# A change to a kernel

A Trainium2 kernel in raw Bass. Each change is traced through the code before it is run; then its result is given, and at the end why.

## The inputs

From the reference program:

~~~python
kernel_name = 'mk_xattn_ffn_d2_seqx_r4_875f87'
~~~

The reference program's inputs, by name, type and shape:

~~~text
x: float32 [8, 256, 256]
ctx_1024: float32 [8, 256, 256]
mask_BxSxS2_bf0: bool [8, 256, 256]
L0_xattn_Wq: float32 [256, 256]
L0_xattn_Wk: float32 [256, 256]
L0_xattn_Wv: float32 [256, 256]
L0_xattn_Wout: float32 [256, 256]
L0_xattn_b_out: float32 [256]
L0_ffn_Wg: float32 [256, 16]
L0_ffn_bg: float32 [16]
L0_ffn_bias: float32 [16]
L0_ffn_W1: float32 [16, 256, 512]
L0_ffn_b1: float32 [16, 512]
L0_ffn_W2: float32 [16, 512, 256]
L0_ffn_b2: float32 [16, 256]
L1_xattn_Wq: float32 [256, 256]
L1_xattn_bq: float32 [256]
L1_xattn_Wk: float32 [256, 256]
L1_xattn_bk: float32 [256]
L1_xattn_Wv: float32 [256, 256]
L1_xattn_bv: float32 [256]
L1_xattn_Wo: float32 [256, 256]
L1_xattn_bo: float32 [256]
L1_ffn_ln_g: float32 [256]
L1_ffn_ln_b: float32 [256]
L1_ffn_Wr: float32 [256, 7]
L1_ffn_W1: float32 [7, 256, 1024]
L1_ffn_W3: float32 [7, 256, 1024]
L1_ffn_W2: float32 [7, 1024, 256]
L1_ffn_W1s: float32 [256, 1024]
L1_ffn_W3s: float32 [256, 1024]
L1_ffn_W2s: float32 [1024, 256]
~~~

## The kernel

This version passes the check below. Parts that the changes do not touch are left out, as marked.

~~~python
from contextlib import ExitStack, contextmanager
import numpy as np
import concourse.bass as bass
from concourse import mybir
F32 = mybir.dt.float32
F32R = mybir.dt.float32r
BF16 = mybir.dt.bfloat16
I32 = mybir.dt.int32
U32 = mybir.dt.uint32
U8 = mybir.dt.uint8
ALU = mybir.AluOpType
ACT = mybir.ActivationFunctionType
AX = mybir.AxisListType
P = 128
B, S, D = 8, 256, 256
T = B * S
NT = T // P
TPB = S // P
DC = D // P
H = 16
DK = D // H
HPC = P // DK
LN_EPS = 1e-5
PARTS = 3
STACK_Q = (0, 0, 0, 1, 1, 2)
STACK_K = (0, 1, 2, 0, 1, 0)
KS = len(STACK_Q) * DK
G = 4
KT = KS + 2 * G
NG = H // G
ROWS = P // G
MASKED = -1e30
# ... lines 33 to 58 left out
def alloc(nc, ctx):
    def sb(name, shape, dt=F32):
        return ctx.enter_context(nc.sbuf_tensor(name, shape, dt))
    m = {"resting": []}
    m["xres"] = sb("xres", [P, NT, D])
    m["mv"] = sb("mv", [P, NT, 2])
    m["rstd"] = sb("rstd", [P, NT])
    m["ident"] = sb("ident", [P, P])
    m["identb"] = sb("identb", [P, P], BF16)
    m["ones"] = sb("ones", [P, P])
    m["before"] = sb("before", [P, P])
    m["minus"] = sb("minus", [P, G, S], BF16)
    m["gate"] = sb("gate", [P, 2, NT])
    m["slot"] = sb("slot", [P, 2, NT], U32)
# ... lines 73 to 97 stand in the diff
    dve.reciprocal(m["rstd"][:], m["rstd"][:])
    dve.drain()
def rstd_steps_scalar(act, m, var_ready, root_ready):
    act.wait_ge(var_ready, 1)
    act.activation(m["rstd"][:], m["rstd"][:], ACT.Sqrt).then_inc(root_ready, 1)
def primed(eng, *signals):
    for s in signals:
        eng.sem_inc(s, 1)
def done(n):
    return n + 2
def before(n):
    return n + 1
def keys_block(nc, m, W, parts_dram, ctxT, vals, scatter):
    ctx = ExitStack()
    with ctx:
        def sb(name, shape, dt=F32):
            return ctx.enter_context(nc.sbuf_tensor(f"{name}_k", shape, dt))
        signal = ctx.enter_context(signals(nc, m["resting"]))
        def sem(name):
            return signal(f"{name}_k")
# ... lines 118 to 125 left out
        parts = sb("cut", [P, 2, PARTS, DC, S], BF16)
# ... lines 127 to 130 left out
        high_ready, parts_ready, parts_stored, parts_free = sems("high_ready"), sems("parts_ready"), sems("parts_stored"), sems("parts_free")
        slots_filled = sems("slots_filled")
        block = ctx.enter_context(nc.Block())
        weights = 16 * 4
        @block.sync
        def _(sp):
            primed(sp, *parts_free)
            def load_context(i, j):
                sp.wait_ge(v_made[j], before(i))
                sp.dma_start(cst[:, j], ctxT.rearrange("(c p) t -> p c t", p=P)[:, :, bass.ds((2 * i + j) * S, S)]).then_inc(ctx_loaded[j], 16)
# ... lines 141 to 158 left out
        def _(pool):
            rows, to = scatter
            for c in range(2):
                for t in range(NT):
                    if c * NT + t >= 2:
                        pool.wait_ge(slots_filled[t % 2], 16 * ((c * NT + t) // 2))
                    pool.indirect_dma_start(to, bass.IndirectOffsetOnAxis(ap=m["slot"][:, c, t:t + 1], axis=0),
                                            rows[:, t, :], None, bounds_check=to.shape[0] - 1,
                                            oob_is_err=False).then_inc(slots_filled[t % 2], 16)
            for filled in slots_filled:
                pool.wait_ge(filled, 16 * NT)
        @block.vector
        def _(dve):
# ... lines 172 to 188 left out
        def _(act):
            primed(act, *k_taken)
            act.wait_ge(w_loaded, weights)
            with act.Fori(0, B // 2) as i:
                for j in range(2):
                    act.wait_ge(k_made[j], done(i))
                    act.wait_ge(parts_free[j], before(i))
                    for c in range(DC):
                        last = act.activation(full[:, j, c, :], ps[:, KB + j, c * S:(c + 1) * S], ACT.Identity, bias=bk[:, c:c + 1])
                    last.then_inc(k_taken[j], 1)
                    act.drain()
                    act.activation(parts[:, j, 0], full[:, j], ACT.Copy).then_inc(high_ready[j], 1)
        @block.tensor
        def _(pe):
            primed(pe, *k_made, *v_made)
            pe.wait_ge(w_loaded, weights)
            with pe.Fori(0, B // 2) as i:
                for j in range(2):
# ... lines 207 to 213 left out
                    pe.wait_ge(v_taken[j], before(i))
# ... lines 215 to 219 left out
def store_parts(eng, parts_dram, w, n, parts, stored):
    dst = parts_dram[w, bass.ds(n, 1)].rearrange("n a c p s -> p (n a c) s")
    eng.dma_start(dst, parts.rearrange("p a c s -> p (a c) s")).then_inc(stored, 16)
def load_stack(eng, stack, j, parts_dram, w, n, loaded):
    for r, part in enumerate((STACK_Q, STACK_K)[w]):
        src = parts_dram[w, bass.ds(n, 1), part].rearrange("n c (d h) s -> d (n c) (h s)", h=HPC)
        eng.dma_start(stack[r * DK:(r + 1) * DK, j].rearrange("d (c h) s -> d c (h s)", h=HPC), src).then_inc(loaded, 16)
def lead(eng, signal, n):
    eng.sem_inc(signal, n)
def free(u):
# ... lines 230 to 236 stand in the diff
    ctx = ExitStack()
    with ctx:
        def sb(name, shape, dt=F32):
            return ctx.enter_context(nc.sbuf_tensor(f"{name}_{layer}", shape, dt))
        signal = ctx.enter_context(signals(nc, m["resting"]))
        def sem(name):
            return signal(f"{name}_{layer}")
        def sems(name, n=2):
            return [sem(f"{name}{j}") for j in range(n)]
        RING = 2
        wo = sb("wo", [P, DC, D])
        bo = sb("bo", [P, D])
        qs, ks = sb("qs", [KT, 2, H, S], BF16), sb("ks", [KT, 2, H, S], BF16)
        stacks = (qs, ks)
# ... lines 251 to 254 left out
        share = sb("share", [P, 2, TPB, G])
        on = sb("on", [P, 2, TPB, H, DK])
        oT = sb("oT", [P, DC, S])
        stats = sb("stats", [P, TPB, 6])
# ... lines 259 to 271 stand in the diff
        rest = sb("rest", [P, len(KINDS), DC, S])
        parts = sb("cut", [P, 2, len(KINDS), PARTS, DC, S], BF16)
        if ctxT is not None:
# ... lines 275 to 295 stand in the diff
        v_made, v_taken = sem("v_made"), sem("v_taken")
        parts_ready = [sem("q_parts_ready"), sem("k_parts_ready")]
        parts_stored, stacks_loaded = sems("parts_stored"), sems("stacks_loaded")
# ... lines 299 to 301 left out
        scoredT, exped, valued, o_ready = sem("scoredT"), sem("exped"), sem("valued"), sem("o_ready")
        o_turned, normed = sem("o_turned"), sem("normed")
        all_turned, all_taken = sem("all_turned"), sem("all_taken")
# ... lines 305 to 318 stand in the diff
        def keys(qt):
            return (qt + 1) * P if causal else S
        def first_q(kt):
            return kt * P if causal else 0
# ... lines 323 to 332 left out
        def fed(n):
            return not isinstance(n, int) or n + FEED < B
        def normed_ahead(n):
            return not isinstance(n, int) or n + NORM < B
# ... lines 337 to 355 left out
        def xres_tile(n, t):
            return m["xres"][:, bass.ds(n * TPB + t, 1), :].rearrange("p a d -> p (a d)")
        def split(eng, f, w):
            j, at = f % 2, KINDS.index(w)
            whole, r, pt = full[:, j, at], rest[:, at], parts[:, j, at]
            eng.wait_ge(taken[w], f + 1)
            if f >= 2:
                eng.wait_ge(parts_stored[j], 16 * len(KINDS) * (f // 2))
            eng.tensor_copy(pt[:, 0], whole)
            eng.drain()
            eng.tensor_tensor(r, whole, pt[:, 0], ALU.subtract)
            eng.drain()
# ... lines 368 to 408 stand in the diff
                if f >= 2:
# ... lines 410 to 423 stand in the diff
                load_context(0)
                load_matrix(wk, "Wk", wk_loaded)
            load_matrix(wq, "Wq", wq_loaded)
            if biased:
                sp.dma_start(bq[:], W["bq"].rearrange("(c p) -> p c", p=P), allow_slow_non_contiguous=True).then_inc(wq_loaded, 16)
# ... lines 429 to 432 left out
            if causal:
                load_flags(0)
            if ctxT is not None:
# ... lines 436 to 460 stand in the diff
            zero_parts = [buf.rearrange("r d -> (r d)").rearrange("(p f) -> p f", p=P) for buf in fill]
            def clear_rows(n):
                for part in zero_parts:
# ... lines 464 to 481 stand in the diff
                if n >= 2:
                    pool.wait_ge(valued, (n - 1) * NG + 2)
                for t in range(TPB):
                    last = pool.tensor_copy(v[:, n % 2, t, :, 0:DK], vals[:, n * TPB + t])
                last.then_inc(v_ready, 1)
            def join_bias(f):
                pool.wait_ge(h_ready, f + 1)
# ... lines 489 to 534 stand in the diff
        @block.vector
        def _(dve):
# ... lines 537 to 549 stand in the diff
                src = ps[:, unit_bank(at, u), :].rearrange("p (h k) -> p h k", h=heads)[:, :, 0:keys(qt)]
                dve.tensor_reduce(tops_at(at[3])[:, qt, x0:x0 + heads], src, AX.X, ALU.max).then_inc(reduced, 1)
# ... lines 552 to 559 left out
            def normalize(at):
# ... lines 561 to 570 left out
                dve.tensor_tensor(on[:, j, :, g * G:(g + 1) * G, :], by_query(at)[:, :, :, 0:DK],
                                  dst.unsqueeze(3).to_broadcast([P, TPB, G, DK]), ALU.mult).then_inc(normed, 1)
            def residual(n):
                dve.wait_ge(bo_joined, n + 1)
                dve.wait_ge(out_made, n + 1)
                xt = m["xres"][:, bass.ds(n * TPB, TPB), :]
                dve.tensor_tensor(xt, xt, ps[:, XB, :].rearrange("p (t d) -> p t d", t=TPB), ALU.add).then_inc(out_taken, 1)
            def statistics(n, t):
                dve.bn_stats(stats[:, t, :], xres_tile(n, t))
            def aggregate(n):
                dve.drain()
                for t in range(TPB):
# ... lines 583 to 602 stand in the diff
                        if g == 3 and u and not first and u <= TPB:
                            statistics(n - 1, u - 1)
                    if more:
# ... lines 606 to 634 stand in the diff
            batches(dve, batch)
            normalize((B - 1, 1, None, NG - 1))
# ... lines 637 to 641 left out
        @block.scalar
        def _(act):
# ... lines 644 to 653 stand in the diff
                act.wait_ge(h_turned, f + 1)
                if not (isinstance(f, int) and f < 2):
                    act.wait_ge(made[0], f - 1)
                act.activation(hT[:, j].rearrange("p c s -> p (c s)"), ps[:, place(f, OB), :], ACT.Copy).then_inc(hT_ready, 1)
            def take_whole(f, j, w):
                bank, to = place(f, (TB, SB)[w]), full[:, j, KINDS.index(w)]
                act.wait_ge(made[w], f + 1)
                if not (isinstance(f, int) and f < 2):
                    act.wait_ge(parts_ready[w], f - 1)
# ... lines 663 to 668 left out
            def take_values(f):
                act.wait_ge(v_made, f + 1)
                act.activation(vals[:, bass.ds(f * TPB, TPB), :, :],
                               ps[:, place(f, OB), :].rearrange("p (t h d) -> p t h d", t=TPB, h=H), ACT.Copy).then_inc(v_taken, 1)
# ... lines 673 to 694 left out
            def batch(n, j, r, first, last):
                for g in range(NG):
# ... lines 697 to 703 left out
                    for x0 in range(G):
                        slot = g * G + x0
# ... lines 706 to 713 stand in the diff
                if 1 in KINDS:
                    take_whole(f, f, 1)
                for t in range(TPB):
                    norm_rows(f, f, t)
                take_turned(f, f)
# ... lines 719 to 726 stand in the diff
        @block.tensor
        def _(pe):
            lead(pe, valued, 2)
            lead(pe, scoredT, AHEAD)
            def turn_rows(f, j):
                pe.wait_ge(h_ready, f + 1)
# ... lines 733 to 758 left out
            def score(at, u):
                n, j, r, g = at
                qt, x0, heads = UNITS[u]
# ... lines 762 to 765 left out
                pe.wait_ge(reduced, free(group(at) * NU + u))
# ... lines 767 to 775 left out
            def turn_tops(at):
                n, j, r, g = at
                pe.wait_ge(top_ready, ready(group(at)))
                pe.wait_ge(exped, free(n * H + g * G))
                for t in range(TPB):
                    last = pe.matmul(ps[KS:KT, TB, t * P:(t + 1) * P], top_parts[:, g % 2, t].rearrange("p a g -> p (a g)"),
                                     m["identb"][:], start=True, stop=True, tile_position=(0, KS))
                last.then_inc(top_turned, 1)
            def scoreT(at, x0):
                n, j, r, g = at
# ... lines 786 to 791 stand in the diff
                    q0 = first_q(kt)
                    out = ps[:, TB + x0 % RING, col:col + S - q0]
# ... lines 794 to 797 left out
                last.then_inc(scoredT, 1)
            def value(at):
# ... lines 800 to 803 left out
                pe.wait_ge(exped, ready(n * H + g * G + G - 1, RING))
# ... lines 805 to 831 left out
            def feed(n, j, r, slot):
# ... lines 833 to 836 left out
                first = isinstance(n, int) and n == 0
# ... lines 838 to 869 left out
            def batch(n, j, r, first, last):
                for g in range(NG):
# ... lines 872 to 889 left out
                    score_next(3)
# ... lines 891 to 896 stand in the diff
                if ctxT is not None:
# ... lines 898 to 909 left out
            for w in KINDS:
                pe.wait_ge(taken[w], FEED)
# ... lines 912 to 918 stand in the diff
            ended = (B - 1, 1, None, NG - 1)
# ... lines 920 to 925 left out
def route_block(nc, m, layer, E, a, hall, shared=None):
    ctx = ExitStack()
    with ctx:
        def sb(name, shape, dt=F32):
            return ctx.enter_context(nc.sbuf_tensor(f"{name}_r{layer}", shape, dt))
        signal = ctx.enter_context(signals(nc, m["resting"]))
        def sem(name):
            return signal(f"{name}_r{layer}")
# ... lines 934 to 938 left out
        bias = sb("bias", [P, 2, E])
# ... lines 940 to 961 left out
        base = sb("base", [P, E])
# ... lines 963 to 972 left out
        var_ready, root_ready = sem("var_ready"), sem("root_ready")
        h_ready, turned, hT_ready = sems("h_ready"), sems("turned"), sems("hT_ready")
# ... lines 975 to 978 left out
        block = ctx.enter_context(nc.Block())
        loads = 16 * 3
        @block.sync
        def _(sp):
            sp.dma_start(wr[:], a["Wr" if capped else "Wg"].rearrange("(c p) e -> p c e", p=P)).then_inc(w_loaded, 16)
            for x, name in enumerate(("ln_g", "ln_b") if capped else ("bg", "bias")):
                dst = lng if capped else bias
                sp.dma_start(dst[:, x, :], a[name].partition_broadcast(P)).then_inc(w_loaded, 16)
            if shared:
                sw, sw_loaded = shared
                sp.dma_start(sw[:], a["W_1"][0].rearrange("f p n -> p f n")).then_inc(sw_loaded, 16)
        @block.gpsimd
        def _(pool):
# ... lines 992 to 1007 left out
        def _(act):
            primed(act, *hT_ready)
            rstd_steps_scalar(act, m, var_ready, root_ready)
            with act.Fori(0, B // 2) as i:
                for j in range(2):
                    act.wait_ge(turned[j], done(i))
                    act.wait_ge(logits_made[j], before(i))
                    act.activation(hT[:, j].rearrange("p c s -> p (c s)"), ps[:, TB + j, :], ACT.Copy).then_inc(hT_ready[j], 1)
            act.wait_ge(gap_ready, 1)
            act.activation(e2[:], e2[:], ACT.Exp).then_inc(gap_exp, 1)
        @block.tensor
        def _(pe):
# ... lines 1020 to 1066 left out
                        last = dve.tensor_scalar(dst[:, j, t, :], m["xres"][:, bass.ds(n, 1), :].rearrange("p a d -> p (a d)"),
                                                 m["mv"][:, bass.ds(n, 1), 0], m["rstd"][:, bass.ds(n, 1)], ALU.subtract, ALU.mult)
# ... lines 1069 to 1109 left out
            then(dve.tensor_scalar(m["gate"][:, 0], e2[:], 1.0, None, ALU.add))
            then(dve.reciprocal(m["gate"][:, 0], m["gate"][:, 0]))
            then(dve.tensor_tensor(m["gate"][:, 1], m["gate"][:, 0], e2[:], ALU.mult))
# ... lines 1113 to 1130 left out
                dve.tensor_copy(m["slot"][:].rearrange("p c t -> p (c t)"), slotf[:])
# ... lines 1132 to 1143 left out
                dve.tensor_copy(m["slot"][:].rearrange("p c t -> p (c t)"), pos[:])
# ... lines 1145 to 1148 left out
def experts0_block(nc, m, a, xe, ye):
    ctx = ExitStack()
    with ctx:
        def sb(name, shape, dt=F32):
            return ctx.enter_context(nc.sbuf_tensor(f"{name}_e0", shape, dt))
        signal = ctx.enter_context(signals(nc, m["resting"]))
        def sem(name):
            return signal(f"{name}_e0")
        def sems(name, n):
            return [sem(f"{name}{j}") for j in range(n)]
        RING = 4
# ... lines 1160 to 1169 left out
        w_loaded, x_loaded, y_stored = sems("w_loaded", RING), sems("x_loaded", RING), sems("y_stored", RING)
        turned, xT_ready, hid_made, hid_ready = sem("turned"), sem("xT_ready"), sem("hid_made"), sem("hid_ready")
        y_made, y_ready, y_free = sem("y_made"), sem("y_ready"), sem("y_free")
        block = ctx.enter_context(nc.Block())
# ... lines 1174 to 1181 left out
        def _(sp):
            sp.dma_start(b1[:], a["b1"]).then_inc(b_loaded, 16)
            sp.dma_start(b2[:].rearrange("p e d -> p (e d)"), a["b2"].rearrange("e d -> (e d)").partition_broadcast(P)).then_inc(b_loaded, 16)
            with sp.Fori(0, NB0 // RING) as i:
                for j in range(RING):
                    n = RING * i + j
                    e = sp.value_load(m["block_expert"][0:1, bass.ds(n, 1)], min_val=0, max_val=E0 - 1)
                    sp.wait_ge(turned, free(n))
                    sp.dma_start(x[:, j], xe[bass.ds(n * P, P), :]).then_inc(x_loaded[j], 16)
                    sp.wait_ge(y_made, free(n))
                    sp.dma_start(w[:, j], a["W_0"][bass.ds(e, 1)].rearrange("a p f -> p (a f)")).then_inc(w_loaded[j], 16)
# ... lines 1193 to 1195 left out
            def store(i, j):
                n = RING * i + j
                pool.wait_ge(y_ready, ready(n, 2))
                pool.dma_start(ye[bass.ds(n * P, P), :], y[:, j]).then_inc(y_stored[j], 16)
# ... lines 1200 to 1295 left out
def experts1_block(nc, m, a, hall, xe, ye, out, sw, sw_loaded):
    ctx = ExitStack()
    with ctx:
        def sb(name, shape, dt=F32):
            return ctx.enter_context(nc.sbuf_tensor(f"{name}_e1", shape, dt))
        signal = ctx.enter_context(signals(nc, m["resting"]))
        def sem(name):
            return signal(f"{name}_e1")
# ... lines 1304 to 1317 left out
        back = sb("back", [P, NT, 2, D])
# ... lines 1319 to 1325 left out
        x_loaded, x_turned, x_staged = sem("x_loaded"), sem("x_turned"), sem("x_staged")
# ... lines 1327 to 1331 left out
        back_loaded, joined, out_stored = [sems(f"back_loaded{n}_") for n in range(NT // 2)], sem("joined"), sem("out_stored")
        block = ctx.enter_context(nc.Block())
# ... lines 1334 to 1480 left out
        def _(dve):
# ... lines 1482 to 1501 left out
                xt = m["xres"][:, lot.tiles[lo]:lot.tiles[lo] + hi - lo].rearrange("p n d -> p (n d)")
                return dve.tensor_tensor(xt, xt, ps[:, YB + lo // 2:YB + hi // 2].rearrange("p b f -> p (b f)"), ALU.add)
            def routed_join(tiles):
                for c in range(2):
                    for t in tiles:
                        xt = m["xres"][:, t]
                        dve.scalar_tensor_tensor(out=xt, in0=back[:, t, c], scalar=m["gate"][:, c, t:t + 1], in1=xt, op0=ALU.mult, op1=ALU.add)
# ... lines 1509 to 1569 left out
        def _(pe):
# ... lines 1571 to 1585 left out
            def first(lot, u):
# ... lines 1587 to 1630 left out
def two_layers(nc, a, out):
    with ExitStack() as ctx:
        m = alloc(nc, ctx)
        xe0 = nc.dram_tensor("rows0", (ROWS0, D), F32, kind="Internal").ap()
        xe1 = nc.dram_tensor("rows1", (ROWS1, D), F32, kind="Internal").ap()
        ye0 = nc.dram_tensor("done0", (ROWS0, D), F32, kind="Internal").ap()
# ... lines 1637 to 1645 stand in the diff
                keys_block(nc, m, W[1], parts[1], a["ctxT"], vals, (hall, xe0))
            experts0_block(nc, m, a, xe0, ye0)
            attend_block(nc, m, 1, W[1], parts[1], vals, (), ye=ye0)
        with nc.sbuf_tensor("hall_1", [P, NT, D], F32) as hall:
            with nc.sbuf_tensor("sw", [P, FC1, W1C], F32) as sw, signals(nc, m["resting"]) as signal:
                sw_loaded = signal("sw_loaded")
                route_block(nc, m, 1, E1, a, hall, shared=(sw, sw_loaded))
# ... lines 1653 to 1666 stand in the diff
        "bq_1": by_channel(i["L1_xattn_bq"]), "bk_1": by_channel(i["L1_xattn_bk"]), "bv_1": i["L1_xattn_bv"], "bo_1": i["L1_xattn_bo"],
        "Wg": i["L0_ffn_Wg"], "bg": i["L0_ffn_bg"], "bias": i["L0_ffn_bias"],
        "W_0": c(np.concatenate([
# ... lines 1670 to 1689 left out
~~~

## The check

Each version is built for the chip and then run in the instruction-level simulator with its race detector on. The run must end, and the outputs must be finite and agree with the reference within bounds. A version can fail by a data race, a semaphore race, a deadlock, NaN or inf, wrong values, a read of memory that it has not written, or a refusal by the build. The simulator fills memory that was never written with NaN and refuses most reads of bytes that still belong to an earlier tile. The race detector takes semaphore waits and drains, with what follows from them, as order. Queue order serves between TensorE's matmuls and transposes, except in the row-tile case below; on another engine it does not order a compute instruction's write after an earlier compute instruction's read, whatever the distance. It also counts as data races, when nothing orders them, two engines on one PSUM bank and 32-partition quadrant, reads included; two matmuls from different row tiles of one tiling mode into one bank and quadrant; and two Pool instructions in which different Q7 cores both read or both write the same 16 partitions, the cores being counted from each operand's start partition. A wait on an engine's compute instruction covers its earlier compute instructions. Most reads of SBUF or PSUM bytes last written under another tensor's name are refused, padding included.

## Change 1, to the kernel above

~~~diff
--- before.py
+++ after.py
@@ -73,25 +73,6 @@
     m["slot_back"] = sb("slot_back", [P, 2, NT], U32)
     m["block_expert"] = sb("block_expert", [P, NB0], I32)
     return m
-def setup_block(nc, m):
-    with nc.Block() as block:
-        @block.gpsimd
-        def _(pool):
-            pool.memset(m["ident"][:], 0.0)
-            pool.memset(m["ones"][:], 1.0)
-            pool.memset(m["before"][:], 1.0)
-            pool.memset(m["minus"][:], 0.0)
-            pool.drain()
-            pool.affine_select(out=m["ident"][:], in_=m["ident"][:], compare_op=ALU.not_equal, fill=1.0,
-                               base=0, pattern=[[-1, P]], channel_multiplier=1)
-            pool.affine_select(out=m["before"][:], in_=m["before"][:], compare_op=ALU.is_gt, fill=0.0,
-                               base=0, pattern=[[1, P]], channel_multiplier=-1)
-            for part in range(2):
-                pool.drain()
-                pool.affine_select(out=m["minus"][:], in_=m["minus"][:], compare_op=ALU.not_equal, fill=-1.0,
-                                   base=-(KS + part * G), pattern=[[-1, G], [0, S]], channel_multiplier=1)
-            pool.drain()
-            pool.tensor_copy(m["identb"][:], m["ident"][:])
 def rstd_steps_vector(dve, m, var_ready, root_ready):
     dve.tensor_scalar(m["rstd"][:], m["mv"][:, :, 1], LN_EPS, None, ALU.add).then_inc(var_ready, 1)
     dve.wait_ge(root_ready, 1)
@@ -230,7 +211,7 @@
     return u + 1
 def ready(u, n=0):
     return u + 1 + n
-def attend_block(nc, m, layer, W, parts_dram, vals, fill, x=None, ctxT=None, masks=None, ye=None):
+def attend_block(nc, m, layer, W, parts_dram, vals, fill, x=None, ctxT=None, masks=None, ye=None, constants=False):
     causal = masks is not None
     KINDS = (1, 0) if ctxT is not None else (0,)
     biased = "bq" in W
@@ -259,13 +240,13 @@
         mv = sb("mv", [P, TPB, 2])
         wq = sb("wq", [P, DC, D])
         bq = sb("bq", [P, DC])
-        row_stats = sb("row_stats", [P, 2, TPB, 6])
-        mean_var = sb("mean_var", [P, 2, TPB, 2])
-        spread = sb("spread", [P, TPB])
-        bits = sb("bits", [P, TPB])
-        near = sb("near", [P, TPB])
-        rstd = sb("rstd", [P, 2, TPB])
-        offset = sb("offset", [P, 2, TPB])
+        row_stats = sb("row_stats", [P, NT, 6])
+        mean_var = sb("mean_var", [P, NT, 2])
+        spread = sb("spread", [P, NT])
+        bits = sb("bits", [P, NT])
+        near = sb("near", [P, NT])
+        rstd = sb("rstd", [P, NT])
+        offset = sb("offset", [P, NT])
         h = sb("h", [P, 2, TPB, D])
         hT = sb("hT", [P, 2, DC, S])
         full = sb("full", [P, 2, len(KINDS), DC, S])
@@ -275,21 +256,23 @@
             wk, wv = sb("wk", [P, DC, D]), sb("wv", [P, DC, D])
             cst = sb("cst", [P, 2, DC, S])
         if ye is not None:
-            back = sb("back", [P, B, 2, TPB, D])
+            back = sb("back", [P, B, TPB, 2, D])
         if fill:
             zeros = sb("zeros", [P, 2048])
         if causal:
             shut = sb("shut", [P, 2, B, TPB, S], BF16)
-            flags = sb("flags", [P, 2, B, TPB, S], U8)
+            flags = sb("flags", [P, 2, B * TPB * S], U8)
             later = sb("later", [P, 2, TPB, S], BF16)
         ps = ctx.enter_context(nc.psum_tensor(f"att_ps_{layer}", [P, 8, 512], F32))
         SB, TB, OB, MB, XB = 0, 2, 4, 6, 7
         wo_loaded, bo_loaded, bo_joined, zeros_stored = sem("wo_loaded"), sem("bo_loaded"), sem("bo_joined"), sem("zeros_stored")
         wq_loaded, wk_loaded, wv_loaded = sem("wq_loaded"), sem("wk_loaded"), sem("wv_loaded")
         x_loaded, ctx_loaded, flags_loaded = sems("x_loaded", 3), sems("ctx_loaded"), sems("flags_loaded")
-        back_loaded, rows_here = ([sem(f"back_loaded{n}") for n in range(B)] if ye is not None else []), sem("rows_here")
-        shut_ready, keys_set = sem("shut_ready"), sem("keys_set")
+        back_loaded = [sem(f"back_loaded{n}") for n in range(B)] if ye is not None else []
+        rows_here = sem("rows_here")
+        shut_ready, later_ready, keys_set = sem("shut_ready"), sem("later_ready"), sem("keys_set")
         spread_ready, root_ready = sem("spread_ready"), sem("root_ready")
+        ident_ready, minus_ready, identb_ready = sem("ident_ready"), sem("minus_ready"), sem("identb_ready")
         h_ready, h_turned, hT_ready = sem("h_ready"), sem("h_turned"), sem("hT_ready")
         made = [sem("q_made"), sem("k_made")]
         taken = [sem("q_taken"), sem("k_taken")]
@@ -305,14 +288,14 @@
         out_made, out_taken = sem("out_made"), sem("out_taken")
         block = ctx.enter_context(nc.Block())
         AHEAD = 2 * H
-        FEED, NORM, GATHER = 2, 3, 4
+        FEED, NORM = 2, 3
         MAGIC = 0x5F3759DF
         SLOTS = {3: ("rows", 0), 5: ("all", 0), 7: ("q", 0), 8: ("q", 1), 10: ("out", 0), 11: ("out", 1)}
         TAKEN = {4: "rows", 6: "all", 9: "q"}
         if ctxT is not None:
             SLOTS.update({0: ("k", 0), 1: ("k", 1), 13: ("v", 0), 14: ("v", 1)})
             TAKEN.update({2: "k", 15: "v"})
-        H_SLOTS = (12, 13)
+        H_SLOTS = (0, 1)
         UNITS = [(0, 0, 4), (1, 0, 2), (1, 2, 2)] if causal else [(t, x, 2) for t in range(TPB) for x in (0, 2)]
         NU = len(UNITS)
         WIDE = S + P if causal else 2 * S
@@ -368,41 +351,38 @@
             eng.tensor_copy(pt[:, 1], r)
             eng.drain()
             eng.tensor_tensor(pt[:, 2], r, pt[:, 1], ALU.subtract).then_inc(parts_ready[w], 1)
-        def combine(eng, f):
-            for c in range(2):
-                for t in range(TPB):
-                    one = back[:, f, c, t]
-                    eng.tensor_scalar(one, one, m["gate"][:, c, f * TPB + t:f * TPB + t + 1], None, ALU.mult)
+        def masks_of(f):
+            return flags[:].rearrange("p w (b k) -> p w b k", b=B)[:, :, f].rearrange("p w (t k) -> p w t k", t=TPB)
+        def close(eng, f):
+            eng.wait_ge(flags_loaded[f >= FEED], 16 * 2)
+            eng.tensor_scalar(shut[:, :, f], masks_of(f), MASKED, None, ALU.mult)
             eng.drain()
-            xt = m["xres"][:, f * TPB:(f + 1) * TPB]
-            eng.tensor_tensor(back[:, f, 0], back[:, f, 0], back[:, f, 1], ALU.add)
+            eng.tensor_tensor(shut[:, :, f], shut[:, :, f], later[:], ALU.add).then_inc(shut_ready, 1)
+        def root(eng, f, n, waited=False):
+            lo = f * TPB
+            if not isinstance(f, int):
+                def of(ap):
+                    return ap[:, bass.ds(lo, n * TPB)]
+            else:
+                def of(ap):
+                    return ap[:, lo:lo + n * TPB]
+            y, nh, b, a, off = of(rstd), of(spread), of(bits), of(near), of(offset)
+            mean, var = of(mean_var[:, :, 0]), of(mean_var[:, :, 1])
+            eng.tensor_scalar(nh, var, LN_EPS, None, ALU.add)
             eng.drain()
-            return eng.tensor_tensor(xt, xt, back[:, f, 0], ALU.add)
-        def root(eng, f):
-            j = f % 2
-            y = rstd[:, j]
-            eng.wait_ge(spread_ready, f + 1)
-            if f >= 2:
-                eng.wait_ge(h_ready, f - 1)
-            eng.tensor_scalar(spread[:], mean_var[:, j, :, 1], LN_EPS, None, ALU.add)
+            eng.tensor_copy(b, nh.bitcast(I32))
+            eng.tensor_scalar(nh, nh, -0.5, None, ALU.mult)
             eng.drain()
-            eng.tensor_copy(bits[:], spread[:].bitcast(I32))
-            eng.tensor_scalar(spread[:], spread[:], -0.5, None, ALU.mult)
-            eng.drain()
-            eng.tensor_scalar(y.bitcast(I32), bits[:], -0.5, float(MAGIC), ALU.mult, ALU.add)
+            eng.tensor_scalar(y.bitcast(I32), b, -0.5, float(MAGIC), ALU.mult, ALU.add)
             for _ in range(3):
                 eng.drain()
-                eng.tensor_tensor(near[:], y, y, ALU.mult)
+                eng.tensor_tensor(a, y, y, ALU.mult)
                 eng.drain()
-                eng.tensor_tensor(near[:], near[:], spread[:], ALU.mult)
+                eng.tensor_tensor(a, a, nh, ALU.mult)
                 eng.drain()
-                eng.tensor_scalar(near[:], near[:], 1.5, None, ALU.add)
-                eng.drain()
-                eng.tensor_tensor(y, y, near[:], ALU.mult)
+                eng.scalar_tensor_tensor(out=y, in0=a, scalar=1.5, in1=y, op0=ALU.add, op1=ALU.mult)
             eng.drain()
-            eng.tensor_scalar(near[:], mean_var[:, j, :, 0], -1.0, None, ALU.mult)
-            eng.drain()
-            eng.tensor_tensor(offset[:, j], near[:], y, ALU.mult).then_inc(root_ready, 1)
+            return eng.scalar_tensor_tensor(out=off, in0=mean, scalar=-1.0, in1=y, op0=ALU.mult, op1=ALU.mult)
         @block.sync
         def _(sp):
             def load_context(f):
@@ -410,14 +390,14 @@
                     sp.wait_ge(v_made, f - 1)
                 sp.dma_start(cst[:, f % 2], ctxT.rearrange("(c p) t -> p c t", p=P)[:, :, f * S:(f + 1) * S]).then_inc(ctx_loaded[f % 2], 16)
             def load_x(part):
-                tiles = (slice(0, TPB), slice(TPB, 2 * TPB), slice(2 * TPB, NT))[part]
-                sp.dma_start(m["xres"][:, tiles], x.rearrange("(n p) d -> p n d", p=P)[:, tiles]).then_inc(x_loaded[part], 16)
+                tiles = (slice(0, TPB), slice(TPB, NORM * TPB), slice(NORM * TPB, NT))[part]
+                sp.dma_start(m["xres"][:, tiles], x[:, tiles]).then_inc(x_loaded[part], 16)
             def load_matrix(dst, name, loaded):
                 sp.dma_start(dst[:], W[name].rearrange("(c p) n -> p c n", p=P)).then_inc(loaded, 16)
             def load_flags(part):
-                some = (slice(0, FEED), slice(FEED, B))[part]
+                some = (slice(0, FEED * TPB * S), slice(FEED * TPB * S, B * TPB * S))[part]
                 for w in range(2):
-                    sp.dma_start(flags[:, w, some], masks[w].rearrange("b (t p) k -> p b t k", p=P)[:, some]).then_inc(flags_loaded[part], 16)
+                    sp.dma_start(flags[:, w, some], masks[:, w, some]).then_inc(flags_loaded[part], 16)
             if x is not None:
                 load_x(0)
             if ctxT is not None:
@@ -436,25 +416,33 @@
                 load_context(1)
             if 1 not in KINDS:
                 for f in range(FEED):
+                    sp.wait_ge(back_loaded[f], 16 * 2 * TPB)
                     load_stack(sp, ks, f, parts_dram, 1, f, stacks_loaded[f])
+            sp.dma_start(bo[:], W["bo"].partition_broadcast(P)).then_inc(bo_loaded, 16)
+            load_matrix(wo, "Wo", wo_loaded)
+            def store(f, i, w):
+                sp.wait_ge(parts_ready[w], f + 1)
+                store_parts(sp, parts_dram, w, f, parts[:, f % 2, i], parts_stored[f % 2])
+            for f in range(FEED):
+                for i, w in enumerate(KINDS):
+                    store(f, i, w)
+                    sp.wait_ge(parts_stored[f], 16 * (i + 1))
+                    load_stack(sp, stacks[w], f, parts_dram, w, f, stacks_loaded[f])
             if x is not None:
                 load_x(2)
-            sp.dma_start(bo[:], W["bo"].partition_broadcast(P)).then_inc(bo_loaded, 16)
-            load_matrix(wo, "Wo", wo_loaded)
             if causal:
                 load_flags(1)
-            for f in range(B):
+            for f in range(FEED, B):
                 j = f % 2
-                if ctxT is not None and 2 <= f + 1 < B:
-                    load_context(f + 1)
-                if f >= FEED:
-                    sp.wait_ge(scoredT, (f + 1) * H)
-                    if 1 not in KINDS:
-                        load_stack(sp, ks, j, parts_dram, 1, f, stacks_loaded[j])
+                if ctxT is not None:
+                    load_context(f)
                 for i, w in enumerate(KINDS):
-                    sp.wait_ge(parts_ready[w], f + 1)
-                    store_parts(sp, parts_dram, w, f, parts[:, j, i], parts_stored[j])
-                    sp.wait_ge(parts_stored[j], 16 * (len(KINDS) * (f // 2) + i + 1))
+                    store(f, i, w)
+                sp.wait_ge(scoredT, (f + 1) * H)
+                if 1 not in KINDS:
+                    load_stack(sp, ks, j, parts_dram, 1, f, stacks_loaded[j])
+                sp.wait_ge(parts_stored[j], 16 * len(KINDS) * (f // 2 + 1))
+                for w in KINDS:
                     load_stack(sp, stacks[w], j, parts_dram, w, f, stacks_loaded[j])
         @block.gpsimd
         def _(pool):
@@ -464,18 +452,10 @@
                     cols = part.shape[1] // B
                     pool.dma_start(part[:, n * cols:(n + 1) * cols], zeros[:, 0:cols]).then_inc(zeros_stored, 16)
             def gather(f):
-                for c in range(2):
-                    for t in range(TPB):
+                for t in range(TPB):
+                    for c in range(2):
                         at = m["slot_back"][:, c, f * TPB + t:f * TPB + t + 1]
-                        pool.indirect_dma_start(back[:, f, c, t], None, ye, bass.IndirectOffsetOnAxis(ap=at, axis=0)).then_inc(back_loaded[f], 16)
-            def add_rows(f):
-                pool.wait_ge(back_loaded[f], 16 * 2 * TPB)
-                combine(pool, f).then_inc(rows_here, 1)
-            def close(f):
-                pool.wait_ge(flags_loaded[f >= FEED], 32)
-                pool.tensor_scalar(shut[:, :, f], flags[:, :, f], MASKED, None, ALU.mult)
-                pool.drain()
-                pool.tensor_tensor(shut[:, :, f], shut[:, :, f], later[:], ALU.add).then_inc(shut_ready, 1)
+                        pool.indirect_dma_start(back[:, f, t, c], None, ye, bass.IndirectOffsetOnAxis(ap=at, axis=0)).then_inc(back_loaded[f], 16)
             def values(n):
                 if ctxT is not None:
                     pool.wait_ge(v_taken, n + 1)
@@ -489,46 +469,68 @@
                 xt = m["xres"][:, f * TPB:(f + 1) * TPB]
                 pool.tensor_tensor(xt, xt, bo[:].unsqueeze(1).to_broadcast([P, TPB, D]), ALU.add).then_inc(bo_joined, 1)
             if ye is not None:
-                for f in range(GATHER):
+                for f in range(NORM):
                     gather(f)
+            if constants:
+                pool.memset(m["ident"][:], 0.0)
+                pool.drain()
+                pool.affine_select(out=m["ident"][:], in_=m["ident"][:], compare_op=ALU.not_equal, fill=1.0,
+                                   base=0, pattern=[[-1, P]], channel_multiplier=1).then_inc(ident_ready, 1)
+                pool.memset(m["minus"][:], 0.0)
+                for part in range(2):
+                    pool.drain()
+                    last = pool.affine_select(out=m["minus"][:], in_=m["minus"][:], compare_op=ALU.not_equal, fill=-1.0,
+                                              base=-(KS + part * G), pattern=[[-1, G], [0, S]], channel_multiplier=1)
+                last.then_inc(minus_ready, 1)
+                pool.tensor_copy(m["identb"][:], m["ident"][:]).then_inc(identb_ready, 1)
             if causal:
                 pool.memset(later[:], 0.0)
-            pool.memset(v[:], 1.0)
-            pool.drain()
-            if causal:
+                pool.drain()
                 for t in range(TPB):
                     pool.affine_select(out=later[:, 0, t], in_=later[:, 0, t], compare_op=ALU.is_ge, fill=MASKED,
                                        base=t * P, pattern=[[-1, S]], channel_multiplier=1)
-                    pool.affine_select(out=later[:, 1, t], in_=later[:, 1, t], compare_op=ALU.is_ge, fill=MASKED,
-                                       base=-t * P, pattern=[[1, S]], channel_multiplier=-1)
+                    last = pool.affine_select(out=later[:, 1, t], in_=later[:, 1, t], compare_op=ALU.is_ge, fill=MASKED,
+                                              base=-t * P, pattern=[[1, S]], channel_multiplier=-1)
+                last.then_inc(later_ready, 1)
+            pool.memset(v[:], 1.0)
+            if constants:
+                pool.memset(m["ones"][:], 1.0)
+                pool.memset(m["before"][:], 1.0)
                 pool.drain()
-                close(0)
+                pool.affine_select(out=m["before"][:], in_=m["before"][:], compare_op=ALU.is_gt, fill=0.0,
+                                   base=0, pattern=[[1, P]], channel_multiplier=-1)
+            pool.drain()
             values(0)
+            if ye is not None:
+                for f in range(NORM, B):
+                    gather(f)
             if causal:
-                close(1)
+                close(pool, 1)
             pool.wait_ge(bo_loaded, 16)
             join_bias(0)
             join_bias(1)
+            if ye is not None:
+                for loaded in back_loaded:
+                    pool.wait_ge(loaded, 16 * 2 * TPB)
+                pool.sem_inc(rows_here, 1)
             if fill:
                 pool.memset(zeros[:], 0.0)
                 pool.drain()
             for n in range(B):
                 f = n + FEED
-                if ye is not None and normed_ahead(n):
-                    add_rows(n + NORM)
                 if n + 1 < B:
                     values(n + 1)
-                if fed(n) and 1 in KINDS:
-                    split(pool, f, 1)
-                if normed_ahead(n):
-                    root(pool, n + NORM)
+                if fed(n):
+                    if 1 in KINDS:
+                        split(pool, f, 1)
+                    join_bias(f)
+                if normed_ahead(n) and ye is not None:
+                    pool.wait_ge(spread_ready, n + 1)
+                    root(pool, n + NORM, 1).then_inc(root_ready, 1)
                 if fed(n):
                     split(pool, f, 0)
                     if causal:
-                        close(f)
-                    join_bias(f)
-                if ye is not None and n + GATHER < B:
-                    gather(n + GATHER)
+                        close(pool, f)
                 clear_rows(n)
             if fill:
                 pool.wait_ge(zeros_stored, 16 * len(fill) * B)
@@ -537,13 +539,17 @@
             lead(dve, reduced, RING)
             lead(dve, normed, 2)
             lead(dve, out_taken, 1)
-            def moments(f, j, t):
-                dve.bn_stats(row_stats[:, j, t, :], xres_tile(f, t))
-            def averages(f, j):
-                dve.drain()
+            def combine(f, t, c):
+                xt = xres_tile(f, t)
+                dve.scalar_tensor_tensor(out=xt, in0=back[:, bass.ds(f, 1), t, c, :].rearrange("p a d -> p (a d)"),
+                                         scalar=m["gate"][:, c, bass.ds(f * TPB + t, 1)], in1=xt, op0=ALU.mult, op1=ALU.add)
+            def moments(f, t):
+                dve.bn_stats(row_stats[:, bass.ds(f * TPB + t, 1), :].rearrange("p a s -> p (a s)"), xres_tile(f, t))
+            def averages(f):
                 for t in range(TPB):
-                    last = dve.bn_aggr(mean_var[:, j, t, :], row_stats[:, j, t, :])
-                last.then_inc(spread_ready, 1)
+                    last = dve.bn_aggr(mean_var[:, bass.ds(f * TPB + t, 1), :].rearrange("p a s -> p (a s)"),
+                                       row_stats[:, bass.ds(f * TPB + t, 1), :].rearrange("p a s -> p (a s)"))
+                return last
             def reduce(at, u):
                 qt, x0, heads = UNITS[u]
                 dve.wait_ge(scored, ready(group(at) * NU + u))
@@ -583,20 +589,33 @@
                     dve.bn_aggr(mv[:, t, :], stats[:, t, :])
                 dve.drain()
                 dve.tensor_copy(m["mv"][:, bass.ds(n * TPB, TPB), :], mv[:])
+            def set_keys(j):
+                for g in range(NG):
+                    last = dve.tensor_copy(ks[KS:KT, j, g * G:(g + 1) * G, :], m["minus"][KS:KT])
+                last.then_inc(keys_set, 1)
             def batch(n, j, r, first, last):
-                f, jf = n + NORM, 1 - j
+                f = n + NORM
+                gathered = ye is not None and normed_ahead(n)
                 for g in range(NG):
                     at = (n, j, r, g)
                     more, started = not (last and g == NG - 1), not (first and g == 0)
                     for u in range(NU):
-                        if g == 1 and u == 0 and normed_ahead(n):
-                            dve.wait_ge(root_ready, f - 1)
-                            if ye is not None:
-                                dve.wait_ge(rows_here, n + 1)
+                        if g == 0 and u == 0 and gathered:
+                            dve.wait_ge(rows_here, 1)
                         if more:
                             reduce(after(at), u)
-                        if g == 1 and normed_ahead(n) and u < TPB:
-                            moments(f, jf, u)
+                        if g == 0 and gathered:
+                            t, c = u % TPB, u // TPB
+                            if u == TPB:
+                                dve.drain()
+                            combine(f, t, c)
+                        if g == 1 and gathered and u < TPB:
+                            if u == 0:
+                                dve.drain()
+                            moments(f, u)
+                        if g in (1, 2) and first and ye is None:
+                            for i in range(2 * ((g - 1) * NU + u), min(2 * ((g - 1) * NU + u + 1), (B - NORM) * TPB)):
+                                moments(NORM + i // TPB, i % TPB)
                         if g == 3 and u == 0 and not first:
                             residual(n - 1)
                             dve.drain()
@@ -606,29 +625,59 @@
                         tops(after(at))
                     if started:
                         normalize(prior(at))
-                    if g == 1 and normed_ahead(n):
-                        averages(f, jf)
+                    if g == 0 and first:
+                        set_keys(1)
+                        if ye is None:
+                            dve.wait_ge(x_loaded[2], 16)
+                    if g == 1 and gathered:
+                        dve.drain()
+                        averages(f).then_inc(spread_ready, 1)
+                    if g == 2 and first and ye is None:
+                        dve.drain()
+                        for i in range(NORM, B):
+                            averages(i)
+                    if g == 3 and first and ye is None:
+                        dve.drain()
+                        root(dve, NORM, B - NORM).then_inc(root_ready, 1)
                     if g == 3 and not first:
                         aggregate(n - 1)
-            for j in range(2):
-                for g in range(NG):
-                    last = dve.tensor_copy(ks[KS:KT, j, g * G:(g + 1) * G, :], m["minus"][KS:KT])
-            last.then_inc(keys_set, 1)
-            for f in range(NORM):
-                if ye is not None:
-                    dve.wait_ge(back_loaded[f], 16 * 2 * TPB)
-                    combine(dve, f)
-                    dve.drain()
-                else:
-                    dve.wait_ge(x_loaded[f], 16)
-                for t in range(TPB):
-                    moments(f, f % 2, t)
-                averages(f, f % 2)
-                root(dve, f)
-                if 1 in KINDS and f < FEED:
-                    split(dve, f, 1)
-                if f >= 1:
-                    split(dve, f - 1, 0)
+            def prepare(f, n):
+                for i in range(f, f + n):
+                    if ye is not None:
+                        dve.wait_ge(back_loaded[i], 16 * 2 * TPB)
+                        for c in range(2):
+                            if c:
+                                dve.drain()
+                            for t in range(TPB):
+                                combine(i, t, c)
+                        dve.drain()
+                    else:
+                        dve.wait_ge(x_loaded[i > 0], 16)
+                    for t in range(TPB):
+                        moments(i, t)
+                dve.drain()
+                for i in range(f, f + n):
+                    averages(i)
+                dve.drain()
+                root(dve, f, n).then_inc(root_ready, 1)
+            prepare(0, 1)
+            if 1 in KINDS:
+                split(dve, 0, 1)
+                prepare(1, NORM - 1)
+                split(dve, 0, 0)
+            else:
+                prepare(1, 1)
+                split(dve, 0, 0)
+                prepare(NORM - 1, 1)
+            if constants:
+                dve.wait_ge(minus_ready, 1)
+            set_keys(0)
+            if causal:
+                dve.wait_ge(later_ready, 1)
+                close(dve, 0)
+            if 1 in KINDS:
+                split(dve, 1, 1)
+            split(dve, 1, 0)
             for u in range(NU):
                 reduce((0, 0, 0, 0), u)
             tops((0, 0, 0, 0))
@@ -644,10 +693,16 @@
             lead(act, exped, RING)
             def norm_rows(f, j, t):
                 if t == 0:
-                    act.wait_ge(root_ready, f + 1)
+                    if ye is not None:
+                        act.wait_ge(root_ready, f + 1)
+                    elif isinstance(f, int):
+                        act.wait_ge(root_ready, (1, 2, 2, 3)[min(f, NORM)])
+                    else:
+                        act.wait_ge(root_ready, 3)
                     if not (isinstance(f, int) and f < 2):
                         act.wait_ge(h_turned, f - 1)
-                last = act.activation(h[:, j, t, :], xres_tile(f, t), ACT.Identity, scale=rstd[:, j, t:t + 1], bias=offset[:, j, t:t + 1])
+                i = bass.ds(f * TPB + t, 1)
+                last = act.activation(h[:, j, t, :], xres_tile(f, t), ACT.Identity, scale=rstd[:, i], bias=offset[:, i])
                 if t == TPB - 1:
                     last.then_inc(h_ready, 1)
             def take_turned(f, j):
@@ -706,8 +761,8 @@
                         take_unit(n, j, slot)
                         act.wait_ge(scoredT, ready(n * H + slot, AHEAD))
                         act.activation(probs[:, g % 2, x0, 0:WIDE], ps[:, TB + x0 % RING, 0:WIDE], ACT.Exp, scale=DK ** -0.5).then_inc(exped, 1)
-                        if slot in H_SLOTS and normed_ahead(n):
-                            norm_rows(n + NORM, 1 - j, H_SLOTS.index(slot))
+                        if slot in H_SLOTS and fed(n):
+                            norm_rows(n + FEED, j, H_SLOTS.index(slot))
             if biased:
                 act.wait_ge(wq_loaded, 32)
             for f in range(FEED):
@@ -719,8 +774,6 @@
                 take_whole(f, f, 0)
                 if ctxT is not None:
                     take_values(f)
-            for t in range(TPB):
-                norm_rows(FEED, FEED % 2, t)
             batches(act, batch)
             take((B - 1, 1, None, NG - 1))
             take_all(B - 1)
@@ -786,6 +839,8 @@
                 hd = g * G + x0
                 if x0 == 0:
                     pe.wait_ge(row_ready, ready(group(at)))
+                if x0 == 0 and g == 0:
+                    pe.wait_ge(keys_set, 1 if isinstance(n, int) and n == 0 else 2)
                 pe.wait_ge(exped, free(n * H + hd))
                 col = 0
                 for kt in range(TPB):
@@ -891,6 +946,8 @@
                     feed(n, j, r, g * G + 2)
                     scoreT(at, 3)
                     feed(n, j, r, g * G + 3)
+            if constants:
+                pe.wait_ge(ident_ready, 1)
             if ctxT is not None:
                 pe.wait_ge(wk_loaded, 16)
             for f in range(FEED):
@@ -912,7 +969,8 @@
             if ctxT is not None:
                 pe.wait_ge(v_taken, FEED)
             pe.wait_ge(wo_loaded, 16)
-            pe.wait_ge(keys_set, 1)
+            if constants:
+                pe.wait_ge(identb_ready, 1)
             for u in range(NU):
                 score((0, 0, 0, 0), u)
             batches(pe, batch)
@@ -1637,9 +1695,8 @@
         ye1 = nc.dram_tensor("done1", (E1 * CAP, D), F32, kind="Internal").ap()
         W = [{n: a[f"{n}_{layer}"] for n in ("Wq", "Wk", "Wv", "Wo", "bq", "bk", "bv", "bo") if f"{n}_{layer}" in a} for layer in range(2)]
         parts = [nc.dram_tensor(f"parts_{layer}", (2, B, PARTS, DC, P, S), BF16, kind="Internal").ap() for layer in range(2)]
-        setup_block(nc, m)
         with nc.sbuf_tensor("vals_0", [P, NT, H, DK], F32) as vals:
-            attend_block(nc, m, 0, W[0], parts[0], vals, (xe0, xe1), x=a["x"], ctxT=a["ctxT"], masks=(a["mask"], a["maskT"]))
+            attend_block(nc, m, 0, W[0], parts[0], vals, (xe0, xe1), x=a["x"], ctxT=a["ctxT"], masks=a["masks"], constants=True)
         with nc.sbuf_tensor("vals_1", [P, NT, H, DK], F32) as vals:
             with nc.sbuf_tensor("hall_0", [P, NT, D], F32) as hall:
                 route_block(nc, m, 0, E0, a, hall)
@@ -1653,14 +1710,13 @@
                 experts1_block(nc, m, a, hall, xe1, ye1, out, sw, sw_loaded)
 def lay_out(i):
     c = np.ascontiguousarray
-    mask = i["mask_BxSxS2_bf0"]
+    masks = np.stack([i["mask_BxSxS2_bf0"], i["mask_BxSxS2_bf0"].transpose(0, 2, 1)])
     def by_channel(w):
         return w.reshape(*w.shape[:-1], DC, HPC, DK).swapaxes(-1, -2).reshape(w.shape)
     a = {
-        "x": i["x"].reshape(T, D),
+        "x": i["x"].reshape(NT, P, D).transpose(1, 0, 2),
         "ctxT": c(i["ctx_1024"].reshape(T, D).T),
-        "mask": mask,
-        "maskT": c(mask.transpose(0, 2, 1)),
+        "masks": masks.reshape(2, B, TPB, P, S).transpose(3, 0, 1, 2, 4).reshape(P, 2, B * TPB * S),
         "Wq_0": by_channel(c(i["L0_xattn_Wq"].T)), "Wk_0": by_channel(c(i["L0_xattn_Wk"].T)), "Wv_0": c(i["L0_xattn_Wv"].T),
         "Wo_0": c(i["L0_xattn_Wout"].T), "bo_0": i["L0_xattn_b_out"],
         "Wq_1": by_channel(i["L1_xattn_Wq"]), "Wk_1": by_channel(i["L1_xattn_Wk"]), "Wv_1": i["L1_xattn_Wv"], "Wo_1": i["L1_xattn_Wo"],
~~~

### Trace

**1. Hunks in order, no judgement.**
- `setup_block` is removed. It wrote `ident`, `ones`, `before`, `minus` and `identb` behind a block end.
- `attend_block` gains `constants`.
- `row_stats`, `mean_var`, `spread`, `bits`, `near`, `rstd` and `offset` are indexed by row tile (NT=16) instead of by parity.
- `back` becomes `[P, B, TPB, 2, D]` and `flags` is flat. New semaphores are `later_ready`, `ident_ready`, `minus_ready` and `identb_ready`.
- `GATHER` goes; `H_SLOTS` is (0, 1).
- The Pool-only `combine` and `root` are replaced; `close` and `root` now take an engine.
- Sync: x and masks arrive pre-laid; stores, stack loads, context and `load_x(2)` are reordered.
- Pool: it builds the constants, gathers early, runs `close(pool, 1)`, joins biases, and runs roots only with `ye`.
- DVE: it gets `combine`, `set_keys`, `prepare` and `close(dve, 0)`, plus statistics inside batch 0.
- ACT: `norm_rows(n + FEED)` runs at slots 0 and 1 under `fed(n)`.
- PE: `keys_set` moves into `scoreT`; waits on `ident_ready` and `identb_ready` are added.
- `lay_out` supplies `masks` and the transposed `x`.

**2. Constants.** Is each constant ready for its first reader? Pool runs memset `ident`, drain, affine_select with `ident_ready`. `minus` has a memset, then a drain before each select, and the last select increments `minus_ready`. `identb` is copied after those drains, so the ident select is complete. PE waits `ident_ready` before the first transposes and `identb_ready` before the first score. DVE waits `minus_ready` before `set_keys(0)`. `before` has a drain between its memset and its select; its readers, like those of `ones`, are in later blocks. Closed by these waits.

**3. `later`.** Memset, drain, four selects on disjoint slices, `later_ready` on the last. A wait on it covers the earlier Pool instructions. DVE does `dve.wait_ge(later_ready, 1)` before `close(dve, 0)`. Pool's own `close(pool, 1)` comes after the drain behind the `v` memset. The contents of `later` are ordered on both engines.

**4. `keys_set`.** `set_keys(0)` makes it 1 before batch 0; `set_keys(1)` makes it 2 in batch 0 at g=0. `scoreT` waits 1 for n=0 and 2 afterwards. Both increments come from DVE in order, so 1 can only mean slot 0 and 2 means both. Closed.

**5. Layer 0 moments and roots.** UNITS has 3 entries, so g=1 gives i=0..5. g=2 gives 6, 7, then 8, 9, then an empty range; `(B - NORM) * TPB` is 10. All ten tiles are covered, after `dve.wait_ge(x_loaded[2], 16)`. `root_ready` is 1 after `prepare(0, 1)`, 2 after `prepare(1, 2)`, and 3 at g=3 of batch 0. ACT asks 1, 2, 2, 3 for f=0, 1, 2, 3. f=3 belongs to batch 1, so no cycle arises. The line issuing `load_x(1)` is left out.

**6. Layer 1.** `prepare` makes `root_ready` 3. Batch n combines f=n+3: u=0,1 take c=0, u=2 drains, u=2,3 take c=1. The g=1 moments follow a drain. `spread_ready` n+1 releases Pool's root, giving `root_ready` n+4. Can DVE's and Pool's increments of `root_ready` swap? Pool's first one waits for `spread_ready` 1, issued by DVE after its third `root_ready`, so no. ACT waits f+1=n+3 for f=n+2, available one batch earlier. `rows_here` follows waits for all eight `back_loaded` at 64, which four gathers of 16 supply. The last f is 7, at n=4.

**7. Root arithmetic.** `scalar_tensor_tensor` computes (a+1.5)·y with drains before each dependent read, and offset = −mean·y. The operands are SBUF only. Whether Pool accepts this form is something the Trainium skill does not say; a small risk remains.

**8. Sync order.** Prelude stores need `parts_ready` 1 and 2 from DVE's splits; flags 0 and the weights are issued before those stores. From f=2, `load_context(f)` waits `v_made` f−1. f=3 is reached after `scoredT` is at least 48, which is lead 32 plus batch 0's 16. Context 3 is wanted only in batch 1. The two stores of one parity are followed by a wait for their full sum, 32·(f//2+1). No cycle is found.

**9. `shut_ready`.** Before, all `close` calls sat on Pool, so a value of k meant the masks of batches 0..k−1. Now `close(dve, 0)` and `close(pool, 1)` both end in `.then_inc(shut_ready, 1)`. Is there an edge between the two? Pool reaches `close(pool, 1)` after its memsets and `values(0)`, which waits `v_taken` 1. It then waits only `flags_loaded[0]` at 32. `v_taken` comes from ACT after its f=0 work, which needs `root_ready` 1 from DVE's `prepare(0, 1)`. DVE's `close(dve, 0)` comes later, after `prepare(1, 2)`, `split(dve, 0, 0)` and `set_keys(0)`. So nothing orders Pool's increment after DVE's, nor DVE's after Pool's: `later_ready` was signalled before the `v` memset.

**10. Does another wait protect the reader?** The PE line that waits `shut_ready` is left out; with one increment per batch it must be met at 1 for batch 0 if it counts batches. Before the first score PE waits `taken` 2, `v_taken` 2, `wo_loaded` and `identb_ready`. The ACT work for f=1 needs `root_ready` 2, earlier on DVE than `close(dve, 0)`. The stack for batch 0 needs `split(dve, 0, 0)`, also earlier. `reduced` has its lead of RING for the first units. The old `keys_set` wait is gone, and `set_keys(0)` precedes the close anyway. So no printed wait carries DVE's close to PE. A wait of 1 can be met by Pool's increment for batch 1 while `shut[:, :, 0]` is still being written.

**11. Other shared counters.** `parts_ready` is incremented by DVE for f=0,1 and by Pool from f=2. Pool's f=2 split waits `taken` 3, which ACT gives inside batch 0. By `feed`, that is after PE work that depends on DVE's reductions, which follow both DVE splits. `bo_joined` is Pool's alone. Only `shut_ready` lacks the edge.

**12. Weighing.** Constants, roots, gathers and queues close. The fault is `shut_ready`, fed by two engines with no order between the first two increments, and it exists on every schedule as an ambiguity. A semaphore race is forecast ahead of the data race on `shut` that it permits. Doubt remains because the consuming wait is unprinted.

Verdict before the run: it fails with a semaphore race (chance of passing: 24 in 100).

### Result

The version was refused by the build.

~~~text
ValueError: I-5589: Engine Pool is invalid for TensorScalarPtr instruction. Must be DVE. A scalar_tensor_tensor runs only on the Vector engine (DVE), and the compiler refuses the program. Use nc.vector.scalar_tensor_tensor
  line 1705, in two_layers: attend_block(nc, m, 1, W[1], parts[1], vals, (), ye=ye0)
  line 447, in attend_block: @block.gpsimd
  line 529, in _: root(pool, n + NORM, 1).then_inc(root_ready, 1)
  line 383, in root: eng.scalar_tensor_tensor(out=y, in0=a, scalar=1.5, in1=y, op0=ALU.add, op1=ALU.mult)
~~~

## Trying a fix

Step 7 left open whether Pool takes this form. The message answers: TensorScalarPtr must be on DVE. All its numbers belong to one call chain, from line 1705 (layer 1) through 447 and 529 to 383. With `ye` set, Pool runs `root(pool, n + NORM, 1)`, and the shared body issues `eng.scalar_tensor_tensor` with scalar 1.5. The change fused the add and the multiply into it; before, they were a `tensor_scalar` and a `tensor_tensor`. The `return` of `root` holds the same slip for the offset. A repair can supply both results through forms that Pool ran before, with a drain before each dependent read. Splitting inside `root` keeps the root on Pool and serves both engines. `combine` also uses the fused form, but only on DVE.

~~~diff
--- before.py
+++ after.py
@@ -381,7 +381,11 @@
                 eng.tensor_tensor(a, a, nh, ALU.mult)
                 eng.drain()
-                eng.scalar_tensor_tensor(out=y, in0=a, scalar=1.5, in1=y, op0=ALU.add, op1=ALU.mult)
+                eng.tensor_scalar(a, a, 1.5, None, ALU.add)
+                eng.drain()
+                eng.tensor_tensor(y, y, a, ALU.mult)
             eng.drain()
-            return eng.scalar_tensor_tensor(out=off, in0=mean, scalar=-1.0, in1=y, op0=ALU.mult, op1=ALU.mult)
+            eng.tensor_scalar(a, mean, -1.0, None, ALU.mult)
+            eng.drain()
+            return eng.tensor_tensor(off, a, y, ALU.mult)
         @block.sync
         def _(sp):
~~~

Both fused instructions leave `root`, so no printed Pool line issues that form. The arithmetic is unchanged, `a` is free after the last drain, and the returned instruction still carries the increment of `root_ready`; no space or semaphore is added. The refusal came before any run, so the unordered increments of `shut_ready` from `close(dve, 0)` and `close(pool, 1)` in step 9 may now show. The reader is left out, and this weighs heavily. Chance of passing: 36 in 100.

The patched version failed with a semaphore race.

~~~text
SemaphoreRace: PE (I-1918) waits for semaphore $115 shut_ready_0 >= 1, which can be met by DVE (I-578) (incremented it to 1) and also by Pool (I-265) (incremented it to 2): on hardware the wait may pass after either.
~~~

### A second try, on top of the first

The first fault is gone: the build accepts `root`, and a second fault that the refusal hid now shows, the one step 9 foresaw. PE's wait for `shut_ready_0` at 1 is I-1918; I-578 is DVE's `close(dve, 0)`, I-265 Pool's `close(pool, 1)`. Each ends in `.then_inc(shut_ready, 1)`. Once the change moved the first close to DVE, Pool needs only `flags_loaded[0]`, its drains and `v_taken` before the second, so its increment may arrive first and stand for batch 0's masks. A repair can put Pool's increment after DVE's. A wait for 1 before `close(pool, 1)` does so and leaves the closes where the change put them. Pool's later closes follow it. Other shared counters need nothing: `spread_ready` orders `root_ready`, and `taken` at 3 orders `parts_ready`.

~~~diff
--- before.py
+++ after.py
@@ -510,4 +510,5 @@
                     gather(f)
             if causal:
+                pool.wait_ge(shut_ready, 1)
                 close(pool, 1)
             pool.wait_ge(bo_loaded, 16)
~~~

Only DVE can meet Pool's new wait, since every Pool increment comes after it, and PE's wait for 1 is then safe. A cycle is the new risk: before `close(dve, 0)` DVE needs loads, the turned and projected rows of batches 0 and 1, `minus_ready` and `later_ready`, and Pool has given its two signals by then. No printed prelude wait needs `bo_joined`. A third fault in left-out lines remains possible. Chance of passing: 72 in 100.

The patched version passed the check.

The runs confirm both repairs in the simulator; the patched version was not run on a chip. Both faults are cured. The patch gives up the fused form on DVE too, where it is allowed, and lets Pool's close of batch 1, and the Pool work behind it, start only after DVE's close. The second try named too much before `close(dve, 0)`: of projected rows DVE needs only those of batch 0 by then, since `split(dve, 1, 1)` and `split(dve, 1, 0)` come after that close. That `taken` at 3 orders `parts_ready` rests partly on left-out `feed` lines.

## Why change 1 failed

The first rule comes from the build's message: `scalar_tensor_tensor` runs only on DVE. In layer 0 `ye` is None, so only DVE calls `root`, and that layer builds. Layer 1 passes `ye=ye0`, and from n=0 Pool calls `root` as well. The removed `root` ran on Pool too, but used only `tensor_scalar`, `tensor_copy` and `tensor_tensor`.

The second rule is the race detector's: an increment that a wait did not count is safe when it is ordered after that wait, or after the increments that it counted. Pool's close of batch 1 was ordered after neither PE's wait nor DVE's close. Before the change Pool issued every close, so its own program order kept the count.

The trace in hindsight. Step 7 met the first fault and left it: the doubt whether Pool accepts the fused form was called "a small risk" without a test. Step 1 also misread the diff. It called the removed `combine` and `root` "Pool-only" and said that `root` "now" takes an engine, but both already took `eng`, and the removed DVE prelude called `combine(dve, f)` and `root(dve, f)`. It also said that `spread`, `bits` and `near` had been indexed by parity, but each was a single `[P, TPB]` buffer that both parities shared.

The diff gave two signs. The removed `root`, shared by Pool and DVE, spelled the product as an add of 1.5, a drain and a `tensor_tensor`, and every other printed `scalar_tensor_tensor` is on `dve`. Step 12 then listed "roots" among the things that close, though step 7 had not closed them. Its verdict forecast a race and did not weigh the refusal, which comes before any run.

Steps 9 and 10 found the second fault, and the first try's run bore them out once the refusal was gone. The doubt in step 12 about the unprinted wait is settled too: PE does wait for 1. In the patched version Pool waits for that count before its own first close.

To carry over. When a helper that takes its engine as an argument gets a new instruction, list every engine that calls it in every layer and check that each may issue it. Replacing separate `tensor_scalar` and `tensor_tensor` steps on Pool by `scalar_tensor_tensor` is refused by the build. When one producer of a counted semaphore moves to another engine, check that each increment that a wait does not count is ordered after that wait or after the increments that it counts.
